# A change to a kernel

A Trainium2 kernel in raw Bass. Each change is traced through the code before it is run; then its result is given, and at the end why.

## The inputs

From the reference program:

~~~python
kernel_name = 'mk_conv_attn_hybrid_d4_conv_nchw512_r4_17d616'
~~~

The reference program's inputs, by name, type and shape:

~~~text
x: float32 [8, 128, 16, 16]
L0_conv_Wb: float32 [16, 128]
L0_conv_Wc: float32 [16, 128]
L0_conv_Wd: float32 [128, 128]
L0_conv_gamma: float32 [1]
L1_conv_W_qkv: float32 [384, 128]
L1_conv_b_qkv: float32 [384]
L1_conv_W_proj: float32 [128, 128]
L1_conv_b_proj: float32 [128]
L2_ffn_Wg: float32 [128, 8]
L2_ffn_W1: float32 [8, 128, 512]
L2_ffn_b1: float32 [8, 512]
L2_ffn_W2: float32 [8, 512, 128]
L2_ffn_b2: float32 [8, 128]
L3_attn_rope_cos: float32 [512, 16]
L3_attn_rope_sin: float32 [512, 16]
L3_attn_W_q: float32 [128, 128]
L3_attn_W_k: float32 [128, 128]
L3_attn_W_v: float32 [128, 128]
L3_attn_W_o: float32 [128, 128]
L3_attn_q_norm_w: float32 [16]
L3_attn_k_norm_w: float32 [16]
L3_ffn_router: float32 [128, 8]
L3_ffn_shared_gate: float32 [128, 64]
L3_ffn_shared_up: float32 [128, 64]
L3_ffn_shared_down: float32 [64, 128]
L3_ffn_W_gate: float32 [8, 128, 64]
L3_ffn_W_up: float32 [8, 128, 64]
L3_ffn_W_down: float32 [8, 64, 128]
~~~

## The kernel

This version passes the check below. Parts that the changes do not touch are left out, as marked.

~~~python
from contextlib import ExitStack
import concourse.bass as bass
from concourse import mybir
from concourse.alu_op_type import AluOpType as ALU
F32 = mybir.dt.float32
BF16 = mybir.dt.bfloat16
I32 = mybir.dt.int32
U32 = mybir.dt.uint32
ACT = mybir.ActivationFunctionType
AX = mybir.AxisListType
P = 128
IMAGES = 8
N = 256
TOKENS = IMAGES * N
GROUPS = 4
W = TOKENS // GROUPS
TILES = W // P
PAIR = W // N
NT = N // P
HEADS, HD = 8, 16
SLOTS = 4
EXPERTS = 8
# ... lines 23 to 28 left out
class Signal:
    def __init__(self, sem, per, ahead):
        self.sem, self.per, self.ahead = sem, per, per if ahead else 0
    def after(self, turn, count=None):
        return turn * self.per + self.ahead + (self.per if count is None else count)
    def before(self, turn):
        return turn * self.per + self.ahead
class Chain:
    def __init__(self, eng, sem, idle=None):
        self.eng, self.sem, self.idle, self.count, self.base = eng, sem, idle, 0, 0
    def turn(self, i, steps):
        self.base, self.count = i * steps, 0
    def __call__(self, ins):
        ins.then_inc(self.sem, 1)
        self.count += 1
        self.eng.wait_ge(self.sem, self.base + self.count)
        if self.idle is not None:
            self.eng.sem_inc(self.idle, 1)
    def ended(self, steps):
        assert self.count == steps, f"a turn has {self.count} linked steps, not {steps}"
def kernel_body(nc, A, out):
    with ExitStack() as ctx:
        def sb(name, shape, dt=F32):
            return ctx.enter_context(nc.sbuf_tensor(name, shape, dt))
        def sem(name):
            return ctx.enter_context(nc.semaphore(name))
        def signal(name, per, ahead=False):
            return Signal(sem(name), per, ahead)
        bank = [ctx.enter_context(nc.psum_tensor(f"bank{k}", [P, 512], F32)) for k in range(8)]
        R = sb("R", [P, TOKENS])
        XN_C = sb("XN_C", [P, TOKENS])
        XN_T = sb("XN_T", [P, TOKENS])
        R_C = sb("R_C", [P, TOKENS])
        ident = sb("ident", [P, P])
# ... lines 63 to 80 left out
        Wg = sb("Wg", [P, EXPERTS])
# ... lines 82 to 91 left out
        router = sb("router", [P, EXPERTS])
        Wgate = sb("Wgate", [P, EXPERTS, EH])
        Wup = sb("Wup", [P, EXPERTS, EH])
        Wdown = sb("Wdown", [P, 4, P])
        Sgate = sb("Sgate", [P, EH])
        Sup = sb("Sup", [P, EH])
        Sdown = sb("Sdown", [EH, P])
        rows_f = sb("rows_f", [3 * EXPERTS, EXPERTS, EH])
        iota_i = sb("iota_i", [P, EXPERTS], I32)
        iota8 = sb("iota8", [P, EXPERTS])
        expert_rows = sb("expert_rows", [3 * EXPERTS, EXPERTS * EH], BF16)
        xs = sb("xs", [P, W])
        v_s = sb("v_s", [P, TILES, P])
        xT_s = sb("xT_s", [P, W])
        E_s = sb("E_s", [P, SLOTS, NT, N])
        ET_s = sb("ET_s", [P, SLOTS, 2, N])
        negmax = sb("negmax", [P, PAIR, HEADS, NT])
        rowsum = sb("rowsum", [P, PAIR, HEADS, NT])
        rinv = sb("rinv", [P, PAIR, HEADS, NT])
        o_raw = sb("o_raw", [P, 2, N])
        rx = sb("rx", [P, NT, 2, P])
        shift = sb("shift", [P, TILES])
        oT = sb("oT", [P, 2, N])
        q_s = o_raw[0:16, :, :].rearrange("p f n -> p (f n)")
# ... lines 116 to 122 stand in the diff
        gm = sb("gm", [P, PAIR, 2])
# ... lines 124 to 131 stand in the diff
        OUT = out.rearrange("b c h w -> c b (h w)")
        def hold(eng):
            eng.sem_inc(idle, 1)
        def rsqrt(on, link, a, n, fused=True):
            y, v, t = rstd[:, a:a + n], var[:, a:a + n], ntmp[:, a:a + n]
            if fused:
                for k in range(RSQRT):
                    newton_step(on, link, k, y, v, t)
                return
            newton_step(on, link, 0, y, v, t)
            for _ in range(3):
                link(on.tensor_tensor(t, y, y, ALU.mult))
                link(on.tensor_tensor(t, t, v, ALU.mult))
                link(on.tensor_scalar(t, t, -0.5, 1.5, ALU.mult, ALU.add))
                link(on.tensor_tensor(y, t, y, ALU.mult))
        RSQRT, RSQRT_POOL = 10, 13
        def newton_step(on, link, k, y, v, t):
            if k == 0:
                link(on.tensor_scalar(y.bitcast(I32), v.bitcast(I32), -0.5, float(0x5F3759DF), ALU.mult, ALU.add))
            elif k % 3 == 1:
                link(on.tensor_tensor(t, y, y, ALU.mult))
            elif k % 3 == 2:
                link(on.scalar_tensor_tensor(t, t, -0.5, v, ALU.mult, ALU.mult))
            else:
                link(on.scalar_tensor_tensor(y, t, 1.5, y, ALU.add, ALU.mult))
        def norm_step(dve, link, k, eps, tiles, done):
            a, n = tiles[0], len(tiles)
# ... lines 159 to 171 left out
            else:
# ... lines 173 to 175 left out
                ins.then_inc(done.sem, 1)
        NORM = 3 + RSQRT
        w_raw, w_c, w_l2, w_l3, w_pads = (sem(n) for n in (
# ... lines 179 to 181 left out
        with nc.Block() as block:
            @block.sync
            def _(sp):
# ... lines 185 to 191 left out
                sp.dma_start(wraw[32:32 + EXPERTS, 6, :], A["L2_ffn_b2"]).then_inc(w_raw, 16)
                for kind in range(2):
                    sp.dma_start(wraw[64 + kind:65 + kind, 6, :], A["L1_conv_b_qkv"][None, kind * P:(kind + 1) * P]).then_inc(w_raw, 16)
                sp.dma_start(gamma_all[:, :], A["L0_conv_gamma"][None, :].broadcast_to([P, 1])).then_inc(w_c, 16)
                sp.dma_start(bv_all[:, :], A["L1_conv_b_qkv"][None, 2 * P:3 * P].broadcast_to([P, P])).then_inc(w_c, 16)
                sp.dma_start(bp_all[:, :], A["L1_conv_b_proj"][None, :].broadcast_to([P, P])).then_inc(w_c, 16)
# ... lines 198 to 200 left out
                sp.dma_start(norm_w[:, 0, :], A["L3_attn_q_norm_w"][None, :].broadcast_to([P, HD])).then_inc(w_l3, 16)
                sp.dma_start(norm_w[:, 1, :], A["L3_attn_k_norm_w"][None, :].broadcast_to([P, HD])).then_inc(w_l3, 16)
                sp.dma_start(Wg[:, :], A["L2_ffn_Wg"]).then_inc(w_l2, 16)
                sp.dma_start(W1[:, :, :], A["L2_ffn_W1"].rearrange("e d f -> d e f")).then_inc(w_l2, 16)
                sp.dma_start(W2[:, :, :], A["L2_ffn_W2"].rearrange("e (q f) c -> f (e q) c", f=P)).then_inc(w_l2, 16)
                for n, name in enumerate(("L3_attn_W_q", "L3_attn_W_k", "L3_attn_W_v")):
                    sp.dma_start(Wqkv3[:, n * P:(n + 1) * P], A[name]).then_inc(w_l2, 16)
                for h in range(HEADS):
                    sp.dma_start(Wo3[32 * (h % SLOTS):32 * (h % SLOTS) + HD, h // SLOTS, :],
                                 A["L3_attn_W_o"][h * HD:(h + 1) * HD, :]).then_inc(w_l2, 16)
# ... lines 211 to 218 left out
            def _(pool):
# ... lines 220 to 247 left out
            def _(pe):
                pe.wait_ge(s_ident, 1)
                pe.wait_ge(w_raw, 9 * 16)
                pe.wait_ge(s_zero, 2)
                for n in range(5):
                    nc.tensor.transpose(bank[n][:, 0:P], wraw[:, n, :], ident[:, :]).then_inc(s_wT, 1)
                nc.tensor.transpose(bank[6][:, 0:P], wraw[:, 6, :], ident[:, :]).then_inc(s_wT, 1)
                pe.wait_ge(s_wp, 1)
                nc.tensor.transpose(bank[6][:, P:2 * P], bias_rows[:, :], ident[:, :]).then_inc(s_wT, 1)
                for half in range(2):
                    nc.tensor.transpose(bank[5][:, half * P:(half + 1) * P], Wp_raw[:, half, :], ident[:, :]).then_inc(s_wT, 1)
            @block.vector
            def _(dve):
# ... lines 261 to 294 left out
        s_S, s_nm, s_E = signal("l0_scores", 2), signal("l0_negmax", 2), signal("l0_exp", 4)
        s_ET, s_ETs, s_O = signal("l0_ET", 2), signal("l0_ET_stored", 2), signal("l0_O", 2)
        s_r, s_rc, s_mm, s_gm, s_done = (signal("l0_r", 1), signal("l0_r_c", 1), signal("l0_moments", 1),
                                         signal("l0_group_moments", 1), signal("l0_done", 1, True))
        s_link = sem("l0_steps")
        with nc.Block() as block:
            @block.sync
            def _(sp):
                with sp.Fori(0, GROUPS) as i:
                    sp.wait_ge(ps_d.sem, ps_d.before(i))
                    sp.dma_start(xs[:, :].rearrange("p (b n) -> p b n", n=N), X[:, bass.ds(i * PAIR, PAIR), :]).then_inc(x_in.sem, 16)
            @block.tensor
            def _(pe):
# ... lines 308 to 352 left out
            def _(act):
                with act.Fori(0, GROUPS) as i:
# ... lines 355 to 363 left out
                    for b in range(PAIR):
                        act.wait_ge(s_nm.sem, s_nm.after(i, b + 1))
                        for t in range(NT):
                            nc.scalar.activation(E_s[:, b, t, 0:N], bank[4 + b][:, t * N:(t + 1) * N], ACT.Exp,
                                                 bias=negmax[:, b, 0, t:t + 1],
                                                 accum_out=rowsum[:, b, 0, t:t + 1]).then_inc(s_E.sem, 1)
            @block.vector
            def _(dve):
                link = Chain(dve, s_link)
                STEPS = 9 + RSQRT
# ... lines 374 to 442 left out
        xs_in = [signal(f"l1_xs_in{b}", 16) for b in range(2)]
# ... lines 444 to 449 left out
        with nc.Block() as block:
            @block.sync
            def _(sp):
# ... lines 453 to 471 left out
            def _(pe):
                pe.sem_inc(p_v.sem, p_v.ahead)
                with pe.Fori(0, GROUPS // 2) as i:
                    for b in range(2):
                        pe.wait_ge(xs_in[b].sem, xs_in[b].after(i))
                        pe.wait_ge(a_qk.sem, a_qk.after(i, b - 1))
                        for kind in range(2):
                            nc.tensor.matmul(bank[3 * b + kind][:, :], Wqk1[:, kind, :], xs2[:, b, :],
                                             start=True, stop=True).then_inc(p_q.sem, 1)
                        pe.wait_ge(v_st.sem, v_st.after(i, b - 1))
                        for t in range(TILES):
                            ins = nc.tensor.matmul(bank[3 * b + 2][:, t * P:(t + 1) * P], xs2[:, b, t * P:(t + 1) * P],
                                                   WvT[:, :], start=True, stop=True)
                        ins.then_inc(p_v.sem, 1)
            @block.scalar
            def _(act):
                act.sem_inc(a_qk.sem, a_qk.ahead)
                with act.Fori(0, GROUPS // 2) as i:
                    for b in range(2):
                        act.wait_ge(s_c3.sem, s_c3.after(i, b - 1))
                        for kind in range(2):
                            act.wait_ge(p_q.sem, p_q.after(i, 2 * b + kind + 1))
                            ins = nc.scalar.activation(qk_f[:, b, kind, :], bank[3 * b + kind][:, :], ACT.Identity,
                                                       bias=bqk[:, kind:kind + 1], scale=HD ** -0.5 if kind == 0 else 1.0)
# ... lines 496 to 503 left out
            def _(dve):
                dve.sem_inc(s_c3.sem, s_c3.ahead)
                dve.sem_inc(v_st.sem, v_st.ahead)
                with dve.Fori(0, GROUPS // 2) as i:
                    for b in range(2):
                        dve.wait_ge(p_v.sem, p_v.after(i, b + 1))
                        nc.vector.tensor_tensor(vall[:, bass.ds((i * 2 + b) * W, W)].rearrange("p (t c) -> p t c", c=P),
                                                bank[3 * b + 2][:, :].rearrange("p (t c) -> p t c", c=P),
                                                bv_all[:, None, :].broadcast_to([P, TILES, P]), ALU.add).then_inc(v_st.sem, 1)
                        dve.wait_ge(s_c1.sem, s_c1.after(i, b + 1))
                        nc.vector.tensor_tensor(qk_f[:, b, :, :], qk_f[:, b, :, :], parts[:, b, 0, :, :], ALU.subtract).then_inc(s_r1.sem, 1)
                    for b in range(2):
                        dve.wait_ge(s_c2.sem, s_c2.after(i, b + 1))
                        nc.vector.tensor_tensor(parts[:, b, 2, :, :], qk_f[:, b, :, :], parts[:, b, 1, :, :], ALU.subtract).then_inc(s_c3.sem, 1)
            @block.gpsimd
            def _(pool):
                nc.gpsimd.memset(v_pad[:, :, :, :, :], 0.0).then_inc(s_vpad, 1)
                pool.wait_ge(s_vpad, 1)
        prep1.close()
        UNITS = PAIR * HEADS
        ET_LAG, PV_LAG = 2, 3
        ON_ACT = 8
# ... lines 526 to 536 left out
        def attention(name, windowed, Wp, qk_in):
            s_v = signal(name + "_v_padded", PAIR)
            s_S, s_nm, s_E = signal(name + "_scores", UNITS, True), signal(name + "_negmax", UNITS), signal(name + "_exp", UNITS)
            s_ET, s_PV = signal(name + "_ET", UNITS), signal(name + "_PV", UNITS, True)
            s_ETs, s_ETa = signal(name + "_ET_stored", UNITS - UNITS // ON_ACT), signal(name + "_ET_stored_act", UNITS // ON_ACT)
            s_o, s_rx, s_rT, s_oT, s_y = (signal(name + "_o", PAIR), signal(name + "_rinv_spread", PAIR), signal(name + "_rinvT", PAIR),
                                          signal(name + "_oT", PAIR), signal(name + "_y", PAIR))
            s_ri, s_mv, s_rs = signal(name + "_rinv", PAIR), signal(name + "_moments", PAIR), signal(name + "_rstd", PAIR)
            s_xn, s_xT, s_kept, s_done = (signal(name + "_xn", PAIR), signal(name + "_xnT", PAIR), signal(name + "_xn_kept", PAIR, True),
                                          signal(name + "_done", PAIR))
            s_link, s_link_p = sem(name + "_steps"), sem(name + "_pool_steps")
# ... lines 548 to 552 left out
            with nc.Block() as block:
                @block.sync
                def _(sp):
                    read_stack(sp, bass.ds(1, 1), 1, qk_in[1])
                    with sp.Fori(1, GROUPS) as i:
                        for b in range(PAIR):
                            sp.wait_ge(s_S.sem, s_S.after(i, (b - 1) * HEADS))
                            read_stack(sp, bass.ds(i * PAIR + b, 1), b, qk_in[b])
                @block.tensor
                def _(pe):
# ... lines 563 to 620 left out
                    def steps(i, s, new):
# ... lines 622 to 654 left out
                def _(act):
                    def steps(i, s, new):
                        r, image = s % HEADS, s // HEADS - 1
                        if r == NORMALISE and exists(i, image - 1):
                            b = (image - 1) % PAIR
                            act.wait_ge(s_rs.sem, s_rs.after(i, image))
                            for t in range(b * NT, (b + 1) * NT):
                                ins = nc.scalar.activation(xn_s[:, t * P:(t + 1) * P], r_s[:, t * P:(t + 1) * P], ACT.Identity,
                                                           bias=shift[:, t:t + 1], scale=rstd[:, t:t + 1])
# ... lines 664 to 673 left out
                        if new:
# ... lines 675 to 677 left out
                            for t in range(NT):
# ... lines 679 to 683 left out
                                ins = nc.scalar.activation(to, of,
                                                           ACT.Exp, bias=negmax[:, s // HEADS, s % HEADS, t:t + 1],
                                                           accum_out=rowsum[:, s // HEADS, s % HEADS, t:t + 1])
# ... lines 687 to 696 left out
                def _(dve):
                    link = Chain(dve, s_link)
                    STEPS = 3
                    def steps(i, s, new):
# ... lines 701 to 723 left out
                        if r == ADD and exists(i, image - 1):
# ... lines 725 to 727 left out
                            dve.wait_ge(s_kept.sem, s_kept.after(i, image - 1))
# ... lines 729 to 738 left out
                            dve.sem_inc(s_mv.sem, 1)
# ... lines 740 to 742 left out
                def _(pool):
                    link = Chain(pool, s_link_p, idle)
                    def pad(i, b):
                        pool.wait_ge(s_PV.sem, s_PV.after(i, (b - 1) * HEADS))
                        hold(pool)
                        nc.gpsimd.tensor_copy(v_pad[:, b, :, :, 0:HD],
                                              vall[:, bass.ds(i * W + b * N, N)].rearrange("p (t h d) -> p t h d", t=NT, d=HD)).then_inc(s_v.sem, 1)
# ... lines 750 to 757 left out
                    def rsqrt_image(i, image):
# ... lines 759 to 765 left out
                        nc.gpsimd.tensor_scalar(shift[:, a:a + NT], shift[:, a:a + NT], -1.0, None, ALU.mult).then_inc(s_rs.sem, 1)
                        link.ended(RSQRT_POOL + 2)
                    def keep(i, image):
                        b = image % PAIR
                        pool.wait_ge(s_xn.sem, s_xn.after(i, image + 1))
# ... lines 771 to 773 left out
                        nc.gpsimd.tensor_copy(R[:, bass.ds(i * W + image * N, N)], r_s[:, b * N:(b + 1) * N]).then_inc(s_kept.sem, 1)
                    pool.sem_inc(s_kept.sem, s_kept.ahead)
                    def turn(i):
                        pad(i, 0)
                        if exists(i, -2):
                            rsqrt_image(i, -2)
                        if exists(i, -1):
                            spread(i, -1)
                        if exists(i, -2):
                            keep(i, -2)
                        pad(i, 1)
                        if exists(i, -1):
                            rsqrt_image(i, -1)
                        spread(i, 0)
                        if exists(i, -1):
                            keep(i, -1)
                    turn(0)
                    with pool.Fori(1, GROUPS) as i:
                        turn(i)
                    rsqrt_image(GROUPS, -2)
                    spread(GROUPS, -1)
                    keep(GROUPS, -2)
                    rsqrt_image(GROUPS, -1)
                    keep(GROUPS, -1)
        attention("l1", False, Wp1, qk_in)
        layer2 = ctx.enter_context(ExitStack())
        def sb2(name, shape, dt=F32):
            return layer2.enter_context(nc.sbuf_tensor(name, shape, dt))
        PB = sb2("PB", [P, GROUPS * 2 * W])
# ... lines 803 to 926 stand in the diff
        D_LAG, RING, RING_G = 3, 4, 2
        Y_STORE, Y_TURN, ADD_Y, NORM_Y = D_LAG, 5, 7, 8
        XN_TURN, XN_KEEP = NORM_Y + NORM + 2, NORM_Y + NORM + 4
        def ff_turns(eng, steps):
            for s in range(FT):
                steps(0, s, True)
            with eng.Fori(1, GROUPS) as i:
                for s in range(FT):
                    steps(i, s, True)
            for s in range(XN_KEEP + 1):
                steps(GROUPS, s, False)
        with nc.Block() as block:
            @block.tensor
            def _(pe):
                def steps(i, s, new):
                    if new:
                        if exists(i, s - 4):
                            pe.wait_ge(s_z.sem, s_z.after(i, s - 3))
                        nc.tensor.matmul(bank[s % 4][:, :], W1[:, s // 4, s % 4 * P:(s % 4 + 1) * P],
                                         XN_C[:, bass.ds(i * W, W)], start=True, stop=True).then_inc(s_U.sem, 1)
                    f = s - D_LAG
                    if exists(i, f) and (new or f < 0):
# ... lines 949 to 958 left out
                    if s == XN_TURN and exists(i, -1):
                        pe.wait_ge(s_xn.sem, s_xn.after(i, 0))
                        for t in range(TILES):
                            ins = nc.tensor.transpose(bank[5][:, t * P:(t + 1) * P], xn_s[:, t * P:(t + 1) * P], ident[:, :])
                        ins.then_inc(s_xT.sem, 1)
                pe.wait_ge(w_l2, 20 * 16)
                ff_turns(pe, steps)
            @block.vector
            def _(dve):
                link = Chain(dve, s_link)
                STEPS = 2 + NORM
                def steps(i, s, new):
                    if new:
# ... lines 972 to 974 left out
                        nc.vector.tensor_tensor(z_s[:, s % RING, :].rearrange("p (w n) -> p w n", w=2),
                                                bank[s % 4][:, None, :].broadcast_to([P, 2, W]),
                                                PB[:, bass.ds(i * 2 * W, 2 * W)].rearrange("p (w n) -> p w n", w=2),
                                                ALU.mult).then_inc(s_z.sem, 1)
# ... lines 979 to 988 left out
            def _(act):
                def steps(i, s, new):
                    if s == Y_STORE and exists(i, -1):
                        act.wait_ge(s_D.sem, s_D.after(i, 0))
                        nc.scalar.activation(y_s[:, :], bank[7][:, :], ACT.Identity, bias=b2two[:, :]).then_inc(s_ys.sem, 1)
                    if new:
                        act.wait_ge(s_z.sem, s_z.after(i, s + 1))
                        if exists(i, s - RING_G):
                            act.wait_ge(s_h.sem, s_h.after(i, s - RING_G + 1))
                        nc.scalar.activation(g_s[:, s % RING_G, :], z_s[:, s % RING, :], ACT.Gelu,
                                             bias=b1[:, s:s + 1]).then_inc(s_g.sem, 1)
                    if s == XN_KEEP and exists(i, -1):
                        act.wait_ge(s_xT.sem, s_xT.after(i, 0))
                        hold(act)
                        nc.scalar.copy(XN_C[:, bass.ds(i * W - W, W)], bank[5][:, :])
                ff_turns(act, steps)
            @block.gpsimd
            def _(pool):
                def steps(i, s, new):
                    if new:
                        pool.wait_ge(s_g.sem, s_g.after(i, s + 1))
                        if exists(i, s - RING):
                            pool.wait_ge(s_D.sem, s_D.after(i, s - RING + 1))
                        nc.gpsimd.tensor_tensor(h_s[:, s % RING, :], g_s[:, s % RING_G, 0:W], g_s[:, s % RING_G, W:2 * W],
                                                ALU.add).then_inc(s_h.sem, 1)
                ff_turns(pool, steps)
# ... lines 1015 to 1025 left out
        xs_in = [signal(f"l3_xs_in{b}", 16) for b in range(2)]
# ... lines 1027 to 1033 left out
        s_link = sem("l3_prep_steps")
        with nc.Block() as block:
            @block.sync
            def _(sp):
# ... lines 1038 to 1056 left out
            def _(pe):
# ... lines 1058 to 1074 left out
            def _(act):
                act.sem_inc(s_st.sem, s_st.ahead)
                with act.Fori(0, GROUPS // 2) as i:
                    for b in range(2):
                        act.wait_ge(s_qp.sem, s_qp.after(i, b - 1))
                        for t in range(TILES):
                            act.wait_ge(s_proj.sem, s_proj.after(i, b * TILES + t + 1))
# ... lines 1082 to 1085 left out
                            nc.scalar.copy(vall[:, bass.ds((i * 2 + b) * W + t * P, P)], bank[t][:, 2 * P:3 * P]).then_inc(s_st.sem, 1)
                        act.wait_ge(s_qks.sem, s_qks.after(i, b + 1))
                        nc.scalar.activation(qa[:, b, :, :], qk3[:, b, :, :], ACT.Square).then_inc(s_sq.sem, 1)
                    for b in range(2):
                        act.wait_ge(s_out[b].sem, s_out[b].before(i))
# ... lines 1091 to 1094 left out
                    for b in range(2):
                        act.wait_ge(s_r1.sem, s_r1.after(i, b + 1))
                        nc.scalar.copy(parts3[:, b, 1, :, :], rest3[:, b, :, :]).then_inc(s_c2.sem, 1)
            @block.vector
            def _(dve):
                link = Chain(dve, s_link)
                STEPS = 3 + RSQRT
                for ahead in (s_qp, s_r1, s_c3):
                    dve.sem_inc(ahead.sem, ahead.ahead)
                with dve.Fori(0, GROUPS // 2) as i:
                    for b in range(2):
# ... lines 1106 to 1112 left out
                        nc.vector.tensor_tensor(flat, flat, rstd[:, 0:heads, None].broadcast_to([P, heads, HD]), ALU.mult).then_inc(s_rms.sem, 1)
# ... lines 1114 to 1121 left out
                        nc.vector.tensor_tensor(qp[:, b, :, :, :].rearrange("p t c (d h) -> p (t c) h d", h=HEADS),
                                                qa[:, b, :, :].rearrange("p t (c h d) -> p (t c) h d", c=2, d=HD),
                                                qb[:, b, :, :].rearrange("p t (c h d) -> p (t c) h d", c=2, d=HD), ALU.add).then_inc(s_qp.sem, 1)
                        link.ended(STEPS)
                    for b in range(2):
                        dve.wait_ge(s_c3.sem, s_c3.after(i, b - 1))
                        dve.wait_ge(s_c1.sem, s_c1.after(i, b + 1))
                        for kind in range(2):
                            ins = nc.vector.tensor_tensor(rest3[:, b, kind, :], bank[4 + 2 * b + kind][:, :], parts3[:, b, 0, kind, :], ALU.subtract)
                        ins.then_inc(s_r1.sem, 1)
                    for b in range(2):
                        dve.wait_ge(s_c2.sem, s_c2.after(i, b + 1))
                        nc.vector.tensor_tensor(parts3[:, b, 2, :, :], rest3[:, b, :, :], parts3[:, b, 1, :, :], ALU.subtract).then_inc(s_c3.sem, 1)
            @block.gpsimd
            def _(pool):
                H = HD // 2
                with pool.Fori(0, GROUPS // 2) as i:
                    for b in range(2):
                        pool.wait_ge(s_rms.sem, s_rms.after(i, b + 1))
                        for t in range(TILES):
                            x = qk3[:, b, t, :].rearrange("p (c h d) -> p c h d", c=2, d=HD)
                            y = qb[:, b, t, :].rearrange("p (c h d) -> p c h d", c=2, d=HD)
                            s = sinw[:, t % NT, :, None, :].broadcast_to([P, 2, HEADS, HD])
                            nc.gpsimd.tensor_tensor(y[:, :, :, 0:H], x[:, :, :, H:HD], s[:, :, :, 0:H], ALU.mult)
                            ins = nc.gpsimd.tensor_tensor(y[:, :, :, H:HD], x[:, :, :, 0:H], s[:, :, :, H:HD], ALU.mult)
# ... lines 1147 to 1156 stand in the diff
        wT = sb("wT", [PARTS * EXPERTS, TOKENS], BF16)
        s_lg, s_sh, s_pe, s_wp, s_wT, s_rT, s_rc = (sem("l3_" + n) for n in (
            "logits", "shifted", "router_exp", "weight_parts", "weightsT", "residualT", "residual_c"))
        s_link = sem("router_steps")
        with nc.Block() as block:
            @block.tensor
            def _(pe):
                for t in range(ALL):
                    ins = nc.tensor.matmul(bank[4][:, t * EXPERTS:(t + 1) * EXPERTS], XN_C[:, t * P:(t + 1) * P],
                                           router[:, :], start=True, stop=True)
                ins.then_inc(s_lg, 1)
                for t in range(ALL):
                    nc.tensor.transpose(bank[t // TILES][:, t % TILES * P:(t % TILES + 1) * P], R[:, t * P:(t + 1) * P],
                                        ident[:, :]).then_inc(s_rT, 1)
                pe.wait_ge(s_rc, GROUPS)
                pe.wait_ge(s_wp, 1)
                for t in range(ALL):
                    nc.tensor.matmul(bank[t // TILES][0:PARTS * EXPERTS, t % TILES * P:(t % TILES + 1) * P],
                                     w_parts[:, t, :, :], identb[:, :], start=True, stop=True).then_inc(s_wT, 1)
            @block.scalar
            def _(act):
                act.wait_ge(s_sh, 1)
                nc.scalar.activation(pr[:, 1, :, :], pr[:, 0, :, :], ACT.Exp).then_inc(s_pe, 1)
                for g in range(GROUPS):
                    act.wait_ge(s_rT, (g + 1) * TILES)
                    nc.scalar.copy(R_C[:, g * W:(g + 1) * W], bank[g][:, :]).then_inc(s_rc, 1)
                for g in range(GROUPS):
                    act.wait_ge(s_wT, (g + 1) * TILES)
                    nc.scalar.copy(wT[:, g * W:(g + 1) * W], bank[g][0:PARTS * EXPERTS, :])
            @block.vector
            def _(dve):
                link = Chain(dve, s_link)
                wide = [P, ALL, EXPERTS]
                dve.wait_ge(s_lg, 1)
                logits = bank[4][:, 0:ALL * EXPERTS].rearrange("p (t e) -> p t e", e=EXPERTS)
                link(nc.vector.tensor_reduce(best[:, 0, :], logits, AX.X, ALU.max))
                nc.vector.tensor_tensor(pr[:, 0, :, :], logits, best[:, 0, :, None].broadcast_to(wide), ALU.subtract).then_inc(s_sh, 1)
# ... lines 1194 to 1219 left out
        with nc.Block() as block:
            @block.tensor
            def _(pe):
                with pe.Fori(0, GROUPS) as i:
                    pe.wait_ge(s_sum.sem, s_sum.before(i))
                    for s in range(BLOCKS + 1):
                        if s < BLOCKS:
# ... lines 1227 to 1231 left out
                            for to, w, done in ((bank[s % 2], Wgate[:, 2 * s:2 * s + 2, :] if s < 4 else Sgate[:, :], s_G),
                                                (bank[2 + s % 2], Wup[:, 2 * s:2 * s + 2, :] if s < 4 else Sup[:, :], s_Up)):
                                nc.tensor.matmul(to[0:m, :], w, XN_C[:, bass.ds(i * W, W)], start=True, stop=True).then_inc(done.sem, 1)
# ... lines 1235 to 1247 left out
            def _(act):
                with act.Fori(0, GROUPS) as i:
                    for n in range(BLOCKS):
                        m = P if n < 4 else EH
                        act.wait_ge(s_G.sem, s_G.after(i, n + 1))
                        if n >= 2:
                            act.wait_ge(s_m.sem, s_m.after(i, n - 1))
                        nc.scalar.activation(a_s[0:m, n % 2, :], bank[n % 2][0:m, :], ACT.Silu).then_inc(s_si.sem, 1)
            @block.vector
            def _(dve):
# ... lines 1258 to 1278 left out
            def _(sp):
                sp.sem_inc(s_out.sem, s_out.ahead)
                with sp.Fori(0, GROUPS) as i:
                    sp.wait_ge(s_sum.sem, s_sum.after(i))
                    sp.dma_start(OUT[:, bass.ds(i * PAIR, PAIR), :], y_s[:, :].rearrange("p (b n) -> p b n", n=N)).then_inc(s_out.sem, 16)
                sp.wait_ge(s_out.sem, 16 * (GROUPS + 1))
# ... lines 1285 to 1304 left out
~~~

## The check

Each version is built for the chip and then run in the instruction-level simulator with its race detector on. The run must end, and the outputs must be finite and agree with the reference within bounds. A version can fail by a data race, a semaphore race, a deadlock, NaN or inf, wrong values, a read of memory that it has not written, or a refusal by the build. The simulator fills memory that was never written with NaN and refuses most reads of bytes that still belong to an earlier tile.

## Change 1, to the kernel above

~~~diff
--- before.py
+++ after.py
@@ -116,7 +116,6 @@
         k_s = oT[0:16, :, :].rearrange("p f n -> p (f n)")
         r_s = sb("r_s", [P, W])
         xn_s = sb("xn_s", [P, W])
-        xc_s = sb("xc_s", [P, W])
         stats = sb("stats", [P, TILES, 6])
         mv = sb("mv", [P, TILES, 2])
         mm_s = sb("mm_s", [P, PAIR, 2])
@@ -124,8 +123,8 @@
         var = sb("var", [P, 64])
         rstd = sb("rstd", [P, 64])
         ntmp = sb("ntmp", [P, 64])
-        top = sb("top", [P, TILES, 8])
-        gate = sb("gate", [P, 6, TILES])
+        top2 = sb("top2", [P, TOKENS // P, 8])
+        gate = sb("gate", [P, 5, TOKENS // P])
         y_s = sb("y_s", [P, W])
         idle = sem("idle")
         X = A["x"].rearrange("b c h w -> c b (h w)")
@@ -803,124 +802,193 @@
         z_s = sb2("z_s", [P, 4, 2 * W])
         g_s = sb2("g_s", [P, 2, 2 * W])
         h_s = sb2("h_s", [P, 4, W])
-        xs_in = signal("l2_xs_in", 16)
-        s_S, s_nm, s_E = signal("l2_scores", 2, True), signal("l2_negmax", 2), signal("l2_exp", 2)
-        s_ET, s_ETs, s_O = signal("l2_ET", 2), signal("l2_ET_stored", 2), signal("l2_O", 2)
-        s_xn, s_xT, s_xTs, s_xc = signal("l2_xn", 1), signal("l2_xnT", 1), signal("l2_xnT_stored", 1), signal("l2_xn_c", 1, True)
-        s_lg, s_gap, s_e, s_p = signal("l2_logits", 1), signal("l2_gap", 1), signal("l2_gate_exp", 1), signal("l2_gates", 1)
-        s_pb, s_done = signal("l2_gate_rows", 2), signal("l2_done", 2, True)
+        def is_image(i, n):
+            return not isinstance(i, int) or i * PAIR + n >= 0
+        def image_turns(eng, steps):
+            for i in range(2):
+                for s in range(PAIR):
+                    steps(i, s, True)
+            with eng.Fori(2, GROUPS) as i:
+                for s in range(PAIR):
+                    steps(i, s, True)
+            for s in range(3):
+                steps(GROUPS, s, False)
+        xs_in = [signal(f"l2_xs_in{b}", 16) for b in range(PAIR)]
+        s_S, s_nm, s_E = signal("l2_scores", PAIR, True), signal("l2_negmax", PAIR), signal("l2_exp", PAIR)
+        s_ET, s_ETs, s_O = signal("l2_ET", PAIR), signal("l2_ET_stored", PAIR), signal("l2_O", PAIR)
+        s_r, s_rs, s_xn, s_xT, s_kept, s_done = (signal("l2_" + n, PAIR) for n in ("r", "rstd", "xn", "xnT", "r_kept", "done"))
         s_link = sem("l2_steps")
         with nc.Block() as block:
             @block.sync
             def _(sp):
                 with sp.Fori(0, GROUPS) as i:
-                    sp.wait_ge(s_S.sem, s_S.before(i))
-                    sp.dma_start(xs[:, :], XN_C[:, bass.ds(i * W, W)]).then_inc(xs_in.sem, 16)
+                    for b in range(PAIR):
+                        sp.wait_ge(s_S.sem, s_S.after(i, b - 1))
+                        sp.dma_start(xs[:, b * N:(b + 1) * N], XN_C[:, bass.ds(i * W + b * N, N)]).then_inc(xs_in[b].sem, 16)
             @block.tensor
             def _(pe):
-                pe.sem_inc(s_S.sem, s_S.ahead)
-                with pe.Fori(0, GROUPS) as i:
-                    pe.wait_ge(xs_in.sem, xs_in.after(i))
-                    pe.wait_ge(s_done.sem, s_done.before(i))
-                    for b in range(PAIR):
+                def steps(i, s, new):
+                    if new:
+                        pe.wait_ge(xs_in[s].sem, xs_in[s].after(i))
+                        if is_image(i, s - 2):
+                            pe.wait_ge(s_E.sem, s_E.after(i, s - 1))
                         for t in range(NT):
-                            a = b * N + t * P
-                            ins = nc.tensor.matmul(bank[b][:, t * N:(t + 1) * N], xs[:, a:a + P], xs[:, b * N:(b + 1) * N],
+                            a = s * N + t * P
+                            ins = nc.tensor.matmul(bank[s][:, t * N:(t + 1) * N], xs[:, a:a + P], xs[:, s * N:(s + 1) * N],
                                                    start=True, stop=True)
                         ins.then_inc(s_S.sem, 1)
-                    for b in range(PAIR):
-                        pe.wait_ge(s_E.sem, s_E.after(i, b + 1))
+                    n = s - 1
+                    b = n % PAIR
+                    if is_image(i, n) and (new or n < 0):
+                        pe.wait_ge(s_E.sem, s_E.after(i, n + 1))
+                        if is_image(i, n - 2):
+                            pe.wait_ge(s_ETs.sem, s_ETs.after(i, n - 1))
                         for t in range(NT):
                             for kt in range(NT):
                                 ins = nc.tensor.transpose(bank[2 + b][:, kt * N + t * P:kt * N + (t + 1) * P],
                                                           E_s[:, b, t, kt * P:(kt + 1) * P], ident[:, :])
                         ins.then_inc(s_ET.sem, 1)
-                    for b in range(PAIR):
-                        pe.wait_ge(s_ETs.sem, s_ETs.after(i, b + 1))
+                    if is_image(i, s - 3) and (new or s < 3):
+                        n = s - 3
+                        pe.wait_ge(s_xn.sem, s_xn.after(i, n + 1))
+                        if is_image(i, n - 2):
+                            pe.wait_ge(s_done.sem, s_done.after(i, n - 1))
+                        for t in range(NT):
+                            a = n % PAIR * N + t * P
+                            ins = nc.tensor.transpose(bank[6 + n % PAIR][:, t * P:(t + 1) * P], xn_s[:, a:a + P], ident[:, :])
+                        ins.then_inc(s_xT.sem, 1)
+                    n = s - 1
+                    if is_image(i, n) and (new or n < 0):
+                        if is_image(i, n - 2):
+                            pe.wait_ge(s_r.sem, s_r.after(i, n - 1))
+                        pe.wait_ge(s_ETs.sem, s_ETs.after(i, n + 1))
                         for t in range(NT):
                             for kt in range(NT):
                                 ins = nc.tensor.matmul(bank[4 + b][:, t * P:(t + 1) * P], ET_s[:, b, kt, t * P:(t + 1) * P],
-                                                       XN_T[:, bass.ds(i * W + (b * NT + kt) * P, P)],
+                                                       XN_T[:, bass.ds(i * W + n * N + kt * P, P)],
                                                        start=(kt == 0), stop=(kt == NT - 1))
                         ins.then_inc(s_O.sem, 1)
-                    pe.wait_ge(s_xn.sem, s_xn.after(i))
-                    for t in range(TILES):
-                        ins = nc.tensor.transpose(bank[6][:, t * P:(t + 1) * P], xn_s[:, t * P:(t + 1) * P], ident[:, :])
-                    ins.then_inc(s_xT.sem, 1)
-                    pe.wait_ge(s_xTs.sem, s_xTs.after(i))
-                    for t in range(TILES):
-                        ins = nc.tensor.matmul(bank[7][:, t * EXPERTS:(t + 1) * EXPERTS], xc_s[:, t * P:(t + 1) * P], Wg[:, :],
-                                               start=True, stop=True)
-                    ins.then_inc(s_lg.sem, 1)
-                    pe.wait_ge(s_p.sem, s_p.after(i))
-                    for w in range(2):
-                        for t in range(TILES):
-                            ins = nc.tensor.transpose(bank[w][:, t * P:(t + 1) * P],
-                                                      gate[:, 3 + w, t:t + 1].broadcast_to([P, P]), ident[:, :])
-                        ins.then_inc(s_pb.sem, 1)
+                pe.sem_inc(s_S.sem, s_S.ahead)
+                image_turns(pe, steps)
             @block.scalar
             def _(act):
-                act.sem_inc(s_done.sem, s_done.ahead)
-                with act.Fori(0, GROUPS) as i:
-                    for b in range(PAIR):
-                        act.wait_ge(s_nm.sem, s_nm.after(i, b + 1))
+                def steps(i, s, new):
+                    if new:
+                        act.wait_ge(s_nm.sem, s_nm.after(i, s + 1))
+                        if is_image(i, s - 2):
+                            act.wait_ge(s_ET.sem, s_ET.after(i, s - 1))
                         for t in range(NT):
-                            ins = nc.scalar.activation(E_s[:, b, t, :], bank[b][:, t * N:(t + 1) * N], ACT.Exp,
-                                                       bias=negmax[:, b, 0, t:t + 1], accum_out=rowsum[:, b, 0, t:t + 1])
+                            ins = nc.scalar.activation(E_s[:, s, t, :], bank[s][:, t * N:(t + 1) * N], ACT.Exp,
+                                                       bias=negmax[:, s, 0, t:t + 1], accum_out=rowsum[:, s, 0, t:t + 1])
                         ins.then_inc(s_E.sem, 1)
-                    act.wait_ge(s_xc.sem, s_xc.before(i))
-                    act.wait_ge(s_xT.sem, s_xT.after(i))
-                    nc.scalar.copy(xc_s[:, :], bank[6][:, :]).then_inc(s_xTs.sem, 1)
-                    act.wait_ge(s_gap.sem, s_gap.after(i))
-                    nc.scalar.activation(gate[:, 1, :], gate[:, 0, :], ACT.Exp).then_inc(s_e.sem, 1)
-                    for w in range(2):
-                        act.wait_ge(s_pb.sem, s_pb.after(i, w + 1))
+                    n = s - 3
+                    if is_image(i, n) and (new or n < 0):
+                        act.wait_ge(s_xT.sem, s_xT.after(i, n + 1))
                         hold(act)
-                        nc.scalar.copy(PB[:, bass.ds(i * 2 * W + w * W, W)], bank[w][:, :]).then_inc(s_done.sem, 1)
+                        nc.scalar.copy(XN_C[:, bass.ds(i * W + n * N, N)], bank[6 + n % PAIR][:, 0:N]).then_inc(s_done.sem, 1)
+                    n = s - 2
+                    if is_image(i, n) and (new or n < 0):
+                        if is_image(i, n - 2):
+                            act.wait_ge(s_xT.sem, s_xT.after(i, n - 1))
+                        act.wait_ge(s_rs.sem, s_rs.after(i, n + 1))
+                        for t in range(n % PAIR * NT, (n % PAIR + 1) * NT):
+                            ins = nc.scalar.activation(xn_s[:, t * P:(t + 1) * P], r_s[:, t * P:(t + 1) * P], ACT.Identity,
+                                                       bias=shift[:, t:t + 1], scale=rstd[:, t:t + 1])
+                        ins.then_inc(s_xn.sem, 1)
+                image_turns(act, steps)
             @block.vector
             def _(dve):
                 link = Chain(dve, s_link)
-                STEPS = 3 + NORM + 3
-                with dve.Fori(0, GROUPS) as i:
-                    link.turn(i, STEPS)
-                    for b in range(PAIR):
-                        dve.wait_ge(s_S.sem, s_S.after(i, b + 1))
-                        nc.vector.tensor_reduce(negmax[:, b, 0, :], bank[b][:, :].rearrange("p (t k) -> p t k", t=NT),
-                                                AX.X, ALU.max, negate=True).then_inc(s_nm.sem, 1)
-                    for b in range(PAIR):
-                        dve.wait_ge(s_ET.sem, s_ET.after(i, b + 1))
-                        nc.vector.tensor_copy(ET_s[:, b, :, :].rearrange("p k n -> p (k n)"), bank[2 + b][:, :]).then_inc(s_ETs.sem, 1)
-                    link(nc.vector.reciprocal(rinv[:, :, 0, :], rowsum[:, :, 0, :]))
-                    dve.wait_ge(s_O.sem, s_O.after(i))
-                    for b in range(PAIR):
+                def steps(i, s, new):
+                    n = s - 2
+                    old = is_image(i, n) and (new or n < 0)
+                    tiles = range(n % PAIR * NT, (n % PAIR + 1) * NT)
+                    if old:
+                        link.turn(i * PAIR + n, NORM)
+                        dve.wait_ge(s_O.sem, s_O.after(i, n + 1))
+                        if is_image(i, n - 2):
+                            dve.wait_ge(s_kept.sem, s_kept.after(i, n - 1))
+                            dve.wait_ge(s_xn.sem, s_xn.after(i, n - 1))
                         for t in range(NT):
-                            a = b * N + t * P
-                            ins = nc.vector.scalar_tensor_tensor(r_s[:, a:a + P], bank[4 + b][:, t * P:(t + 1) * P],
+                            a = n * N + t * P
+                            b = n % PAIR
+                            ins = nc.vector.scalar_tensor_tensor(r_s[:, b * N + t * P:b * N + (t + 1) * P],
+                                                                 bank[4 + b][:, t * P:(t + 1) * P],
                                                                  rinv[:, b, 0, t:t + 1], R[:, bass.ds(i * W + a, P)],
                                                                  ALU.mult, ALU.add)
-                    link(ins)
-                    hold(dve)
-                    link(nc.vector.tensor_copy(R[:, bass.ds(i * W, W)], r_s[:, :]))
-                    for k in range(NORM + 1):
-                        norm_step(dve, link, k, 1e-5, range(TILES), s_xn)
-                    dve.wait_ge(s_lg.sem, s_lg.after(i))
-                    hold(dve)
-                    for t in range(TILES):
-                        ins = nc.vector.max(top[:, t, :], bank[7][:, t * EXPERTS:(t + 1) * EXPERTS])
-                    link(ins)
-                    nc.vector.tensor_tensor(gate[:, 0, :], top[:, :, 1], top[:, :, 0], ALU.subtract).then_inc(s_gap.sem, 1)
-                    dve.wait_ge(s_e.sem, s_e.after(i))
-                    link(nc.vector.tensor_scalar(gate[:, 2, :], gate[:, 1, :], 1.0, None, ALU.add))
-                    link(nc.vector.reciprocal(gate[:, 3, :], gate[:, 2, :]))
-                    nc.vector.tensor_tensor(gate[:, 4, :], gate[:, 1, :], gate[:, 3, :], ALU.mult).then_inc(s_p.sem, 1)
-                    link.ended(STEPS)
+                        ins.then_inc(s_r.sem, 1)
+                        dve.wait_ge(s_r.sem, s_r.after(i, n + 1))
+                        norm_step(dve, link, 0, 1e-5, tiles, s_xn)
+                    if new:
+                        dve.wait_ge(s_S.sem, s_S.after(i, s + 1))
+                        nc.vector.tensor_reduce(negmax[:, s, 0, :], bank[s][:, :].rearrange("p (t k) -> p t k", t=NT),
+                                                AX.X, ALU.max, negate=True).then_inc(s_nm.sem, 1)
+                    if old:
+                        for k in range(1, 6):
+                            norm_step(dve, link, k, 1e-5, tiles, s_xn)
+                    if is_image(i, s - 1) and (new or s < 1):
+                        b = (s - 1) % PAIR
+                        dve.wait_ge(s_ET.sem, s_ET.after(i, s))
+                        if is_image(i, s - 3):
+                            dve.wait_ge(s_O.sem, s_O.after(i, s - 2))
+                        nc.vector.tensor_copy(ET_s[:, b, :, :].rearrange("p k n -> p (k n)"), bank[2 + b][:, :]).then_inc(s_ETs.sem, 1)
+                        nc.vector.reciprocal(rinv[:, b, 0, :], rowsum[:, b, 0, :])
+                    if old:
+                        for k in range(6, NORM):
+                            norm_step(dve, link, k, 1e-5, tiles, s_xn)
+                        a = tiles[0]
+                        nc.vector.scalar_tensor_tensor(shift[:, a:a + NT], mv[:, a:a + NT, 0], -1.0, rstd[:, a:a + NT],
+                                                       ALU.mult, ALU.mult).then_inc(s_rs.sem, 1)
+                        link.ended(NORM)
+                image_turns(dve, steps)
             @block.gpsimd
             def _(pool):
-                pool.sem_inc(s_xc.sem, s_xc.ahead)
                 with pool.Fori(0, GROUPS) as i:
-                    pool.wait_ge(s_xTs.sem, s_xTs.after(i))
-                    hold(pool)
-                    nc.gpsimd.tensor_copy(XN_C[:, bass.ds(i * W, W)], xc_s[:, :]).then_inc(s_xc.sem, 1)
+                    for b in range(PAIR):
+                        pool.wait_ge(s_r.sem, s_r.after(i, b + 1))
+                        hold(pool)
+                        nc.gpsimd.tensor_copy(R[:, bass.ds(i * W + b * N, N)], r_s[:, b * N:(b + 1) * N]).then_inc(s_kept.sem, 1)
+        ALL = TOKENS // P
+        s_lg, s_gap, s_e, s_p, s_pb, s_pbs = (sem("l2_" + n) for n in (
+            "logits", "gap", "gap_exp", "gates", "gate_rows", "gate_rows_kept"))
+        s_link = sem("l2_gate_steps")
+        with nc.Block() as block:
+            @block.tensor
+            def _(pe):
+                pe.wait_ge(w_l2, 20 * 16)
+                for t in range(ALL):
+                    ins = nc.tensor.matmul(bank[7][:, t * EXPERTS:(t + 1) * EXPERTS], XN_C[:, t * P:(t + 1) * P], Wg[:, :],
+                                           start=True, stop=True)
+                ins.then_inc(s_lg, 1)
+                pe.wait_ge(s_p, 1)
+                for g in range(GROUPS):
+                    for w in range(2):
+                        k = 2 * g + w
+                        if k >= 4:
+                            pe.wait_ge(s_pbs, k - 3)
+                        for t in range(TILES):
+                            ins = nc.tensor.transpose(bank[k % 4][:, t * P:(t + 1) * P],
+                                                      gate[:, 3 + w, g * TILES + t:g * TILES + t + 1].broadcast_to([P, P]), ident[:, :])
+                        ins.then_inc(s_pb, 1)
+            @block.scalar
+            def _(act):
+                act.wait_ge(s_gap, 1)
+                nc.scalar.activation(gate[:, 1, :], gate[:, 0, :], ACT.Exp).then_inc(s_e, 1)
+                for k in range(2 * GROUPS):
+                    act.wait_ge(s_pb, k + 1)
+                    nc.scalar.copy(PB[:, k * W:(k + 1) * W], bank[k % 4][:, :]).then_inc(s_pbs, 1)
+            @block.vector
+            def _(dve):
+                link = Chain(dve, s_link)
+                dve.wait_ge(s_lg, 1)
+                for t in range(ALL):
+                    ins = nc.vector.max(top2[:, t, :], bank[7][:, t * EXPERTS:(t + 1) * EXPERTS])
+                link(ins)
+                nc.vector.tensor_tensor(gate[:, 0, :], top2[:, :, 1], top2[:, :, 0], ALU.subtract).then_inc(s_gap, 1)
+                dve.wait_ge(s_e, 1)
+                link(nc.vector.tensor_scalar(gate[:, 2, :], gate[:, 1, :], 1.0, None, ALU.add))
+                link(nc.vector.reciprocal(gate[:, 3, :], gate[:, 2, :]))
+                nc.vector.tensor_tensor(gate[:, 4, :], gate[:, 1, :], gate[:, 3, :], ALU.mult).then_inc(s_p, 1)
         s_U, s_z, s_g, s_h, s_D = (signal(n, FT) for n in ("ff_up", "ff_gated", "ff_gelu", "ff_hidden", "ff_down"))
         s_ys, s_yT, s_xn, s_xT = (signal("ff_y_stored", 1), signal("ff_yT", 1), signal("ff_xn", 1), signal("ff_xnT", 1))
         s_link = sem("ff_steps")
@@ -1147,10 +1215,8 @@
                         ins.then_inc(s_rot.sem, 1)
         prep3.close()
         attention("l3", True, Wo3, qk_in3)
-        ALL = TOKENS // P
         pr = sb("pr", [P, 4, ALL, EXPERTS])
         best = sb("best", [P, 3, ALL])
-        top2 = sb("top2", [P, ALL, 8])
         top2i = sb("top2i", [P, ALL, 8], U32)
         top2f = sb("top2f", [P, ALL, 8])
         w_parts = sb("w_parts", [P, ALL, PARTS, EXPERTS], BF16)
~~~

### Trace

1. Hunks in order.
 - `xc_s` goes.
 - `top` becomes `top2 [P,16,8]`, and `gate` becomes `[P,5,16]`.
 - The layer-2 block is rewritten per image: banks 0-1 scores, 2-3 E transposed, 4-5 output, 6-7 normalised transpose. Its semaphores are `xs_in[2]`, `s_S s_nm s_E s_ET s_ETs s_O`, `s_r s_rs s_xn s_xT s_kept s_done` and `s_link`.
 - `image_turns` runs i=0,1 in Python, 2..3 in `Fori`, then three tail steps.
 - A new gate block covers all 16 token tiles: bank 7 logits, banks 0-3 gate rows into `PB`.
 - `ALL` moves up, and the later `top2` goes.

2. Space and names. `xc_s` frees 2048 bytes per partition. `top2` is 512 bytes, moved rather than added. `gate` grows from 96 to 320. The total shrinks. `ALL` is defined before `pr` uses it. Semaphores go from 18 to 22 here, and the full count cannot be formed from the printed lines.

3. Indices. With PAIR=2, step (i,s) works on image k=2i+s. PE transposes E and multiplies for k-1, and transposes `xn_s` for k-3. DVE finishes k-2. At i=4 the tail s=0,1,2 has k=8,9,10, so PE's k-1 gives image 7 at s=0, DVE's k-2 gives 6 and 7, and k-3 gives 5, 6 and 7. Conditions `n < 0`, `s < 1` and `s < 3` admit exactly these. All eight images are covered once.

4. Does `is_image` returning True for a register create an impossible wait? At i=2, s=0, n=-3, PE waits `s_done.after(2,-4)` = 4-4 = 0, which is met at once. `link.turn(i * PAIR + n, NORM)` gives base 0 at (1,0), 13 at (1,1), and 78 and 91 in the tail. The old `STEPS = 3 + NORM + 3`, with six links outside the norm, shows that k=0..NORM-1 are the 13 linked steps; `link.ended(NORM)` agrees.

5. Input and scores. SP waits `s_S.after(i,b-1)`: 1 and 2 on turn 0, covered by the ahead of 2; then 3 for image 2, meaning image 0's scores are done, so xs half 0 is free. PE waits `xs_in[s].after(i)` = 16(i+1), and `s_E` for image k-2 before rewriting bank s. `s_E` follows `s_nm`, so DVE's read of that bank is over too. XN_C's writer for an image depends on that image's own load through the whole chain.

6. E and ET. ACT rewrites `E_s[:, s]` after `s_ET` of k-2. Bank 2+b is rewritten after `s_ETs` of n-2. DVE rewrites `ET_s` after `s_O` of image k-3, the same slot as k-1. In PE, `b` is set from s-1 before the middle block changes `n`, and `n` is restored while `b` is untouched; bank 4+b is therefore right. The offset `i * W + n * N + kt * P` equals the old address. Bank 4+b is reused only after `s_r` of n-2.

7. r_s, xn_s, shift. DVE's write of image n waits `s_kept` and `s_xn` of n-2, which release `r_s`, `rstd` and `shift`. The norm reads `r_s` after `dve.wait_ge(s_r.sem, s_r.after(i, n + 1))`. ACT writes `xn_s` after `s_xT` of n-2 and `s_rs` of n. Bank 6+n%2 is rewritten after `s_done` of n-2. The bodies inside `norm_step` are left out. R is overwritten by Pool only after `s_r`, whose producer has read it.

8. Cycle of waits? At step k, PE gives S(k), then needs E(k-1) from ACT step k-1, gives ET(k-1), then needs xn(k-3), ACT step k-1, which needs rs(k-3) from DVE step k-1, and then ETs(k-1) from DVE step k. DVE step k first needs O(k-2) from PE step k-1, then S(k) and ET(k-1). ACT step k needs nm(k), xT(k-3) and rs(k-2). Every arrow goes to an earlier step or an earlier point of the same step, so nothing locks.

9. Gate block. Sixteen matmuls fill bank 7 columns 0..127; `s_lg` 1 releases the maxima. `link(ins)` precedes the read of `top2`; both gate steps are linked, with `s_gap`, `s_e` and `s_p` between engines. Gate rows: k=4 waits `s_pbs` 1, k=7 waits 4, so each bank k%4 is copied first. `k*W` equals the former `i*2W + w*W`. The arithmetic matches.

10. Who orders `rinv`? The old line was `link(nc.vector.reciprocal(rinv...))`, with a wait on completion. The new one is bare: `nc.vector.reciprocal(rinv[:, b, 0, :], rowsum[:, b, 0, :])`. Its input is ready, since `s_ET` implies `s_E`. Its consumer is `scalar_tensor_tensor(... rinv[:, b, 0, t:t + 1] ...)` in the next step, on the same engine, as a pointer scalar.

11. Does something in between wait on a DVE completion after the reciprocal? For image 1 the reciprocal is in step (1,0), where `old` is true, so norm steps 6..12 follow with linked waits. VectorE is a strict FIFO, so a wait on a later instruction covers the reciprocal. The same holds for images 2 to 7; image 7's lies in tail step s=0 beside image 6's norm.

12. Image 0: its reciprocal is in step (0,1). There n=-1 and `is_image(0,-1)` is false, so `old` is false and no norm step follows. It is the last DVE instruction of that step. Step (1,0) has n=-2, image 0, and begins with `dve.wait_ge(s_O.sem, ...)` for value 1. `is_image(1,-4)` is false, so no other wait. Then the STT reads `rinv[:, 0, 0, 0:1]`.

13. Does `s_O` = 1 imply the reciprocal? PE's product waits `s_ETs` 1, incremented by the `tensor_copy` issued before the reciprocal. The increment is attached to the copy and says nothing of the next instruction. The reciprocal carries no `then_inc`. A wait is a sequencer instruction and puts no engine instruction between them. The Trainium skill's VectorE page says the drain does not make a same-engine read-after-write safe, and that a [P,1] result used as the next op's scalar operand reads stale without a semaphore. In time PE's work likely hides the gap, but no edge exists.

14. Forecast. Step counts, bank reuse and gate layout hold. The one open access is DVE's write then read of `rinv` slot 0 for image 0, unordered on every schedule as far as semaphores go. The race detector should report it before any value is compared. The remaining doubt is whether the long wait on `s_O` satisfies it.

Verdict before the run: it fails with a data race (chance of passing: 27 in 100).

### Result

The version failed with a data race.

~~~text
RaceCondition: Single-core race (core 0)
READ(rinv) without proper synchronization with prior op WRITE(rinv) which is DVE instruction #349, but this READ is only synchronized with DVE instructions through #348.
Prior Instruction I-2570 : DVE Reciprocal out=[dt.float32@rinv_set:[[32, 128], [1, 2]]] in=[dt.float32@rowsum_set:[[32, 128], [1, 2]]] 
Current Instruction I-2572 : DVE TensorScalarPtr wait:S[l2_O]>=1 out=[dt.float32@r_s_set:[[512, 128], [1, 128]]] in=[dt.float32@bank4_set:[[512, 128], [1, 128]], dt.float32@rinv_set:[[32, 128], [1, 1]], dt.float32@R_set:[[2048, 128], [1, 128]]] op0=AluOpType.mult reverse0=False op1=AluOpType.add reverse1=False apply_transpose=False is_tensor_scalar_addr=False is_scalar_tensor_tensor=True is_tensor_tensor_scan=False negate_second_output=False 
~~~

## Trying a fix

Steps 12 and 13 found it: DVE #349 is the bare `reciprocal`, #348 the `tensor_copy` whose increment lies behind `S[l2_O]>=1`, and I-2572 reads `rinv`. Issuing the reciprocal before that copy puts it under the same increment, without a new semaphore or link count.

~~~diff
--- before.py
+++ after.py
@@ -932,6 +932,6 @@
                         if is_image(i, s - 3):
                             dve.wait_ge(s_O.sem, s_O.after(i, s - 2))
+                        nc.vector.reciprocal(rinv[:, b, 0, :], rowsum[:, b, 0, :])
                         nc.vector.tensor_copy(ET_s[:, b, :, :].rearrange("p k n -> p (k n)"), bank[2 + b][:, :]).then_inc(s_ETs.sem, 1)
-                        nc.vector.reciprocal(rinv[:, b, 0, :], rowsum[:, b, 0, :])
                     if old:
                         for k in range(6, NORM):
~~~

The copy completes after the reciprocal in VectorE's queue, so `s_ETs` and then `s_O` cover both for every image. `rowsum` is ready through `s_ET`, and the previous reader of the `rinv` slot is an image two back, followed by linked waits. No count or space changes. The remaining risk is a second fault in the rewritten block or behind the left-out `norm_step` lines, which the first report would have hidden. Chance of passing: 88 in 100.

The patched version passed the check.

The patched version passed (it was not run on a chip), which confirms that one pair of lines out of order was all the check objected to. The patch cures the fault: the reciprocal stays free of a wait of its own, and every image gets the same cover.

## Why change 1 failed

The deciding rule: a semaphore increment on a compute instruction covers its own instruction and the compute that precedes it on that strict FIFO queue, nothing after it. It comes from the race message and the queue order. Before the change `link(...)` gave the reciprocal its own increment and wait.

Chip harm is unclear. The page measured back-to-back operations. PE's four matmuls lie in between and likely hide a two-element reciprocal, but nothing guarantees it (not run).

The trace in hindsight. Steps 10 to 13 decided it and hold: the bare reciprocal, image 0 as the case without linked norm steps behind it, and the reach of `s_O`.

Recounted and right: 18 and 22 semaphores, `gate` 96 to 320 bytes, bases 0, 13, 78 and 91, `s_S` waits 1, 2 and 3, `s_pbs` 1 and 4.

The first result settles step 14's doubt: the long wait on `s_O` does not satisfy the checker. Step 7 left the bodies inside `norm_step` open, since they are not printed; the finding does not rest on them. The trace named no second fault, and the patched version showed none.

To carry over. When a linked step loses its wait in a software-pipelined rewrite, check in the first trips, where the work that usually follows it is skipped, whether the semaphore the consumer waits on comes from a compute instruction at or after the producer on its queue. An increment on the instruction just before the producer does not cover the producer.
